# LayerNorm variance and inverse-sigma path moved to a row-major [32, 64] layout accumulated in PSUM, with group-norm centering scaled on the Vector engine only

A Trainium2 kernel in raw Bass, reviewed for correctness before it was run.

## The reference

~~~python
import numpy as np
import jax
import jax.numpy as jnp
def _softmax(x, axis=-1):
    return jax.nn.softmax(x, axis=axis)
def _gelu(x):
    return jax.nn.gelu(x, approximate=True)
def _silu(x):
    return jax.nn.silu(x)
def _sigmoid(x):
    return jax.nn.sigmoid(x)
def _layernorm(x, axis=-1, eps=1e-05):
    m = jnp.mean(x, axis=axis, keepdims=True)
    v = jnp.var(x, axis=axis, keepdims=True)
    return (x - m) / jnp.sqrt(v + eps)
def _scatter_add(tgt, idx, src, axis=0):
    return tgt.at[idx].add(src)
def _segment_sum(src, seg, n):
    return jax.ops.segment_sum(src, seg, n)
kernel_name = 'mk_conv_preact_d1_conv_nchw384_r4_08fc31'
def setup_inputs(seed: int=0):
    np.random.seed(seed)
    _w = jnp.asarray
    def _rec_inputs():
        import jax
        import jax.numpy as jnp
        _gk = jax.random.key(seed)
        x = -0.0002221 + 1 * jax.random.normal(jax.random.fold_in(_gk, 1), (16, 96, 16, 16), jnp.float32)
        return x
    x = _rec_inputs()
    def _L0_conv_setup():
        import jax, jax.numpy as jnp
        import numpy as np
        BANDLIMIT = 0.5
        STEP_SCALE = 1.0
        LN_EPS = 1e-05
        def _layernorm(x, g, b):
            mu = jnp.mean(x, axis=-1, keepdims=True)
            xc = x - mu
            inv = jax.lax.rsqrt(jnp.mean(xc * xc, axis=-1, keepdims=True) + LN_EPS)
            return xc * inv * g + b
        key = jax.random.key(seed)
        ks = jax.random.split(key, 12)
        B, C, H, W = (16, 96, 16, 16)
        P = 48
        x = jax.random.normal(ks[0], (B, C, H, W), dtype=jnp.float32)
        ln1_g = 1.0 + 0.1 * jax.random.normal(ks[1], (C,), dtype=jnp.float32)
        ln1_b = 0.1 * jax.random.normal(ks[2], (C,), dtype=jnp.float32)
        lam_re = -(0.3 + jax.random.uniform(ks[3], (P,), dtype=jnp.float32))
        lam_im = jnp.pi * jnp.arange(P, dtype=jnp.float32)
        Lambda = jnp.stack([lam_re, lam_im], axis=-1)
        Bmat = jax.random.normal(ks[4], (P, C, 2), dtype=jnp.float32) / np.sqrt(C)
        Cmat = jax.random.normal(ks[5], (C, P, 2), dtype=jnp.float32) / np.sqrt(P)
        D = jax.random.normal(ks[6], (C,), dtype=jnp.float32)
        log_step = jax.random.uniform(ks[7], (P,), dtype=jnp.float32, minval=float(np.log(0.001)), maxval=float(np.log(0.1)))
        ln2_g = 1.0 + 0.1 * jax.random.normal(ks[8], (C,), dtype=jnp.float32)
        ln2_b = 0.1 * jax.random.normal(ks[9], (C,), dtype=jnp.float32)
        W_enc = jax.random.normal(ks[10], (2 * C, C), dtype=jnp.float32) / np.sqrt(C)
        W_dec = jax.random.normal(ks[11], (C, C), dtype=jnp.float32) / np.sqrt(C)
        return {'x': x, 'ln1_g': ln1_g, 'ln1_b': ln1_b, 'Lambda': Lambda, 'Bmat': Bmat, 'Cmat': Cmat, 'D': D, 'log_step': log_step, 'ln2_g': ln2_g, 'ln2_b': ln2_b, 'W_enc': W_enc, 'W_dec': W_dec}
    _L0_conv_all = _L0_conv_setup()
    _L0_conv_in = {k: v for k, v in _L0_conv_all.items() if k in ('ln1_g', 'ln1_b', 'Lambda', 'Bmat', 'Cmat', 'D', 'log_step', 'ln2_g', 'ln2_b', 'W_enc', 'W_dec')}
    del _L0_conv_all
    return {'x': x, 'L0_conv_ln1_g': _L0_conv_in['ln1_g'], 'L0_conv_ln1_b': _L0_conv_in['ln1_b'], 'L0_conv_Lambda': _L0_conv_in['Lambda'], 'L0_conv_Bmat': _L0_conv_in['Bmat'], 'L0_conv_Cmat': _L0_conv_in['Cmat'], 'L0_conv_D': _L0_conv_in['D'], 'L0_conv_log_step': _L0_conv_in['log_step'], 'L0_conv_ln2_g': _L0_conv_in['ln2_g'], 'L0_conv_ln2_b': _L0_conv_in['ln2_b'], 'L0_conv_W_enc': _L0_conv_in['W_enc'], 'L0_conv_W_dec': _L0_conv_in['W_dec']}
def reference(x, L0_conv_ln1_g, L0_conv_ln1_b, L0_conv_Lambda, L0_conv_Bmat, L0_conv_Cmat, L0_conv_D, L0_conv_log_step, L0_conv_ln2_g, L0_conv_ln2_b, L0_conv_W_enc, L0_conv_W_dec):
    import jax
    import jax.numpy as jnp
    def _L0_conv_ref(x, ln1_g, ln1_b, Lambda, Bmat, Cmat, D, log_step, ln2_g, ln2_b, W_enc, W_dec):
        import jax, jax.numpy as jnp
        import numpy as np
        BANDLIMIT = 0.5
        STEP_SCALE = 1.0
        LN_EPS = 1e-05
        def _layernorm(x, g, b):
            mu = jnp.mean(x, axis=-1, keepdims=True)
            xc = x - mu
            inv = jax.lax.rsqrt(jnp.mean(xc * xc, axis=-1, keepdims=True) + LN_EPS)
            return xc * inv * g + b
        Bsz, C, H, W = x.shape
        u = x.reshape(Bsz, C, H * W).transpose(0, 2, 1)
        fx = _layernorm(u, ln1_g, ln1_b)
        res = fx
        lam = Lambda[..., 0] + 1j * Lambda[..., 1]
        Bc = Bmat[..., 0] + 1j * Bmat[..., 1]
        Cc = Cmat[..., 0] + 1j * Cmat[..., 1]
        step = STEP_SCALE * jnp.exp(log_step)
        freqs = step / STEP_SCALE * jnp.abs(Lambda[..., 1]) / (2.0 * jnp.pi)
        mask = (freqs < BANDLIMIT * 0.5).astype(Cc.dtype)
        Cc = Cc * mask
        lam_bar = jnp.exp(lam * step)
        B_bar = ((lam_bar - 1.0) / lam)[:, None] * Bc
        Bu = jnp.einsum('ph,blh->blp', B_bar, fx.astype(B_bar.dtype))
        lam_el = jnp.broadcast_to(lam_bar, Bu.shape)
        def binop(a, b):
            return (a[0] * b[0], b[0] * a[1] + b[1])
        _, xs = jax.lax.associative_scan(binop, (lam_el, Bu), axis=1)
        y = 2.0 * jnp.real(jnp.einsum('hp,blp->blh', Cc, xs)) + D * fx
        y = jax.nn.gelu(y, approximate=False) + res
        fy = _layernorm(y, ln2_g, ln2_b)
        z = fy @ W_enc.T
        z1, z2 = jnp.split(z, 2, axis=-1)
        z = z1 * jax.nn.gelu(z2, approximate=False)
        y = z @ W_dec.T + fy
        return y.transpose(0, 2, 1).reshape(Bsz, C, H, W)
    def _gn(v, G=32, eps=1e-05):
        B_, C_, H_, W_ = v.shape
        g = v.reshape(B_, G, C_ // G, H_, W_)
        m = jnp.mean(g, axis=(2, 3, 4), keepdims=True)
        s = jnp.var(g, axis=(2, 3, 4), keepdims=True)
        return ((g - m) / jnp.sqrt(s + eps)).reshape(v.shape)
    def _ln_c(v, eps=1e-06):
        m = jnp.mean(v, axis=1, keepdims=True)
        s = jnp.var(v, axis=1, keepdims=True)
        return (v - m) / jnp.sqrt(s + eps)
    def _ln_t(v, eps=1e-05):
        m = jnp.mean(v, axis=-1, keepdims=True)
        s = jnp.var(v, axis=-1, keepdims=True)
        return (v - m) / jnp.sqrt(s + eps)
    def _to_tokens(v):
        B_, C_, H_, W_ = v.shape
        return v.reshape(B_, C_, H_ * W_).transpose(0, 2, 1)
    def _from_tokens(t, like):
        B_, C_, H_, W_ = like.shape
        return t.transpose(0, 2, 1).reshape(B_, C_, H_, W_)
    x = x + _L0_conv_ref(_gn(x), L0_conv_ln1_g, L0_conv_ln1_b, L0_conv_Lambda, L0_conv_Bmat, L0_conv_Cmat, L0_conv_D, L0_conv_log_step, L0_conv_ln2_g, L0_conv_ln2_b, L0_conv_W_enc, L0_conv_W_dec)
    return x
_drawn_inputs = setup_inputs
def setup_inputs(seed=0):
    import zlib
    import numpy as np
    out = dict(_drawn_inputs(seed))
    spreads = {}
    factors = {}
    for name, (base, spread) in spreads.items():
        noise = np.random.default_rng([zlib.crc32(name.encode()), seed]).standard_normal(out[name].shape)
        drawn = base * np.exp(spread * noise) if base else spread * noise
        out[name] = jnp.asarray(drawn.astype(out[name].dtype))
    for name, factor in factors.items():
        out[name] = (out[name] * factor).astype(out[name].dtype)
    return out
~~~

## The kernel before

This version passed the check below.

Parts that the change does not touch are left out, as marked.

~~~python
from contextlib import ExitStack
import concourse.bass as bass
from concourse import mybir
import numpy as np
ALU = mybir.AluOpType
ACT = mybir.ActivationFunctionType
F32 = mybir.dt.float32
BF16 = mybir.dt.bfloat16
I32 = mybir.dt.int32
B, C, L = 16, 96, 256
P2 = 96
T = 8
NA = L // T
HB = B // 2
HC = HB * L
RC = HB * NA
TILE = 512
NT = HC // TILE
RT = TILE // RC
CH = 128
NCH = HC // CH
NPART = 3
SR = NPART * NCH
PV = (4, 2)
WARM = (9, 2, 6)
GROUP = 3
NGRP = GROUP * L
GN_EPS = 1e-5
LN_EPS = 1e-5
POWERS = list(range(T + 1)) + [2 * T, 4 * T, 8 * T, 16 * T]
NK = len(POWERS)
K16 = POWERS.index(2 * T)
NX = 6
NDBL = 4
TWO_PI_HI = 6.28125
TWO_PI_MID = 0.0019340515136718750
TWO_PI_LO = 2 * np.pi - TWO_PI_HI - TWO_PI_MID
PI_BELOW = 3.1415925
ROUND = 1.5 * 2.0 ** 23
RSQRT_SEED = float(0x5F1FFFF9)
RSQRT_SCALE = 64.0 / 9.0
(LR, LI, LS, RHO, NRHO, G1, B1, DD, G2, B2, ONE, KV) = range(12)
NS = KV + NK
(M_NM, M_GD, M_GV, M_P, M_ID, M_SW, M_B, M_BS, M_C, M_CS, M_B1, M_WD, M_WE) = [96 * i for i in range(13)]
NM = M_WE + 192
N_EARLY = M_SW
def s5_block(nc, x, small, mats, mask_in, out):
    ctx = ExitStack()
    with ctx:
        def sb(name, shape, dt=F32):
            return ctx.enter_context(nc.sbuf_tensor(name, shape, dt))
        def sem(name):
            return ctx.enter_context(nc.semaphore(name))
        xs = sb("xs", [C, B, L])
        gl = sb("gl", [C, 2, HC])
        xc = sb("xc", [C, 2, HC])
        sq = sb("sq", [C, 2, HC])
        fx = sb("fx", [C + 1, 2, HC])
        w = sb("w", [P2, 2, HC])
# ... lines 60 to 62 left out
        Z = sb("Z", [P2, 2, HB, NA])
        zz, gz, ost = w, y2, sq
        sm = sb("sm", [96, NS])
        mt = sb("mt", [96, NM])
        rotT = sb("rotT", [96, T, 96])
        rotX = sb("rotX", [96, 2, NX, 96])
        bst = sb("bst", [96, C + 1])
        bt1 = sb("bt1", [96, C])
        um = sb("um", [C + 1, T, 96])
        yl = sb("yl", [96, 2, T, 96])
        dm = sb("dm", [96, 96])
        pm = sb("pm", [96, B, 96])
        bcm = sb("bcm", [SR, NCH, 96], BF16)
        cmask = sb("cmask", [128, NCH + 128])
        idb = sb("idb", [128, 128], BF16)
        vecs = sb("vecs", [96, 3])
        db = sb("db", [96, 1])
        tb = sb("tb", [96, 20, NK])
        sc = sb("sc", [96, 21])
        st = sb("st", [C, B, 6])
        gn = sb("gn", [C, 2, 8, HB])
        gdev = sb("gdev", [C, 2, HB, 2])
        rs = sb("rs", [CH, 2, 4, NCH])
        parts = sb("parts", [CH, 2, NPART, NCH], BF16)
        rows = sb("rows", [SR, 2, CH], BF16)
        ps = ctx.enter_context(nc.psum_tensor("ps", [128, 8, TILE], F32))
        in_small, in_early, in_mats, in_mask = sem("in_small"), sem("in_early"), sem("in_mats"), sem("in_mask")
        in_x = [sem(f"in_x{k}") for k in range(4)]
        norm_steps = sem("norm_steps")
        par_steps = sem("par_steps")
        pool_chain = sem("pool_chain")
# ... lines 94 to 100 left out
        umat_done = sem("umat_done")
        um_ready = sem("um_ready")
        rotx_ready = sem("rotx_ready")
        yl_ready = sem("yl_ready")
        dm_ready = sem("dm_ready")
        bcm_ready = sem("bcm_ready")
        idb_ready = sem("idb_ready")
        vecs_done = sem("vecs_done")
        vecs_ready = sem("vecs_ready")
        ones_ready = sem("ones_ready")
        gn_stats = sem("gn_stats")
        gn_mean = sem("gn_mean")
        gn_dev = sem("gn_dev")
        gn_var = sem("gn_var")
        gn_copy = sem("gn_copy")
        gn_shift = sem("gn_shift")
        bias_done, bias_ready = sem("bias_done"), sem("bias_ready")
        pm_vec, pm_pool = sem("pm_vec"), sem("pm_pool")
        centered = [sem("centered1"), sem("centered2")]
        squared = [sem("squared1"), sem("squared2")]
        taken = [sem("taken1"), sem("taken2")]
        variance = [sem("variance1"), sem("variance2")]
        parts_ready = [sem("parts_ready1"), sem("parts_ready2")]
        turned = [sem("turned1"), sem("turned2")]
        inv_ready = [sem("inv_ready1"), sem("inv_ready2")]
        inv_bcast = [sem("inv_bcast1"), sem("inv_bcast2")]
        fx_ready, fy_ready = sem("fx_ready"), sem("fy_ready")
        u_done = sem("u_done")
        w_first = sem("w_first")
        w_local = [sem("w_local_a"), sem("w_local_b")]
# ... lines 131 to 156 left out
        (STEP, Y1, TH, RE, EXP, REC, NEG, T1, T2, T3, T4, CRE, CIM, DEN, ABSI, MASK, MR, MI, EXP1, REC1, POS) = range(21)
        def tbl(k, n=NK, at=0):
            return tb[:, k, at:at + n]
        def scol(k):
# ... lines 161 to 164 left out
        ZD = {(0, 0): (0, 0), (0, 1): (0, 2), (0, 2): (0, 1), (0, 3): (0, 3)} | {(1, i): (1, i) for i in range(NT)}
        block = ctx.enter_context(nc.Block())
        @block.sync
        def _(sp):
            for k in range(3):
                sp.dma_start(xs[:, 4 * k:4 * k + 4, :], x[:, 4 * k:4 * k + 4, :]).then_inc(in_x[k], 16)
            sp.dma_start(mt[:, N_EARLY:], mats[:, N_EARLY:]).then_inc(in_mats, 16)
            sp.dma_start(xs[:, 12:16, :], x[:, 12:16, :]).then_inc(in_x[3], 16)
            for n in range(2 * NT):
# ... lines 174 to 177 left out
            sp.wait_ge(stored, 16 * 2 * NT)
        @block.gpsimd
        def _(pool):
            n = [0]
            def chain(ins):
                n[0] += 1
                ins.then_inc(pool_chain, 1)
            def settle():
                pool.wait_ge(pool_chain, n[0])
            nc.gpsimd.memset(fx[96:97, :, :], 1.0).then_inc(ones_ready, 1)
            nc.gpsimd.memset(Z[:, :, :, 0:1], 0.0).then_inc(ones_ready, 1)
            pool.wait_ge(in_early, 16)
            for H in range(2):
                pool.wait_ge(gn_shift, H + 1)
                for k in range(PV[H], HB):
                    nc.gpsimd.tensor_scalar(pm[:, HB * H + k, :], m(M_P), gn[:, H, 5, k:k + 1], None,
                                            ALU.mult).then_inc(pm_pool, 1)
            pool.wait_ge(cos_ready, 1)
            nc.gpsimd.tensor_tensor(
                rotT[:, :, :], m(M_ID).unsqueeze(1).broadcast_to([96, T, 96]),
                tbl(COS, T).unsqueeze(2).broadcast_to([96, T, 96]), ALU.mult).then_inc(rotcos_ready, 1)
            pool.wait_ge(in_mats, 16)
            def combine(dst, mat_a, ca, mat_b, cb, n_mats):
                def mat(c):
                    return m(c).unsqueeze(1).broadcast_to([96, n_mats, 96])
                def coef(c):
                    return c.unsqueeze(2).broadcast_to([96, n_mats, 96])
                chain(nc.gpsimd.tensor_tensor(dst[:, 0], mat(mat_a), coef(ca), ALU.mult))
                chain(nc.gpsimd.tensor_tensor(dst[:, 1], mat(mat_b), coef(cb), ALU.mult))
                settle()
                return nc.gpsimd.tensor_tensor(dst[:, 0], dst[:, 0], dst[:, 1], ALU.add)
            def second_input(H):
                yv = y2[:, H, :].rearrange("c (m b) -> c b m", b=T)
                for i in (0, 2):
                    pool.wait_ge(gl_ready, NT * H + i + 1)
                    nc.gpsimd.tensor_tensor(
                        yv[:, RT * i:RT * (i + 1), :], cols(gl, H, i).rearrange("c (b m) -> c b m", b=RT),
                        cols(fx, H, i).rearrange("c (b m) -> c b m", b=RT), ALU.add).then_inc(y2_pool, 1)
            def residual(H):
                for i in range(NT):
                    pool.wait_ge(fy_ready, NT * H + i + 1)
                    nc.gpsimd.tensor_tensor(
                        cols(res, H, i), cols(fy, H, i),
                        xs[:, HB * H + 2 * i:HB * H + 2 * i + 2, :].rearrange("c n l -> c (n l)"),
                        ALU.add).then_inc(res_ready, 1)
            pool.wait_ge(tables_ready, 1)
            combine(rotX, M_ID, tbl(XCO, NX), M_SW, tbl(XSI, NX), NX).then_inc(rotx_ready, 1)
            combine(yl, M_C, tbl(CU, T), M_CS, tbl(SU, T), T).then_inc(yl_ready, 1)
# ... lines 226 to 230 left out
        @block.scalar
        def _(act):
            act.dma_start(sm[:, :], small).then_inc(in_small, 16)
            act.dma_start(mt[:, 0:N_EARLY], mats[:, 0:N_EARLY]).then_inc(in_early, 16)
            act.dma_start(cmask[:, :], mask_in).then_inc(in_mask, 16)
            act.wait_ge(in_mask, 16)
            nc.scalar.activation(idb[:, :], cmask[:, NCH:], ACT.Copy).then_inc(idb_ready, 1)
            nc.scalar.activation(bcm[:, :, :], cmask[0:SR, 0:NCH].unsqueeze(2).broadcast_to([SR, NCH, 96]),
                                 ACT.Copy).then_inc(bcm_ready, 1)
            act.wait_ge(angles_ready, 1)
            nc.scalar.activation(tbl(SIN), tbl(RED), ACT.Sin).then_inc(sines_ready, 1)
            nc.scalar.activation(tbl(SH), tbl(RED), ACT.Sin, scale=0.5).then_inc(sines_ready, 1)
            def group_bias(H):
                act.wait_ge(bias_done, H + 1)
                nc.scalar.activation(gn[:, H, 7, 0:HB], bank(1, 2 * H + 1)[0:96, HB:2 * HB],
                                     ACT.Copy).then_inc(bias_ready, 1)
            def evacuate_batch(H, n, t, func, ready):
                act.wait_ge(centered[0], HB * H + 2 * (n // 2) + 2)
                if n == 0:
                    act.wait_ge(bias_ready, H + 1)
                nc.scalar.activation(
                    t[:, H, :].rearrange("c (b n a) -> c n b a", b=T, n=HB)[:, n],
                    bank(H, n // 2)[0:96, L * (n % 2):L * (n % 2 + 1)].rearrange("c (a b) -> c b a", b=T),
                    func, bias=gn[:, H, 7, n:n + 1]).then_inc(ready, 1)
            def centered_values(H, first, last):
                for n in range(first, last):
                    evacuate_batch(H, n, xc, ACT.Identity, taken[0])
            def squares(H, first, last):
                for n in range(first, last):
                    evacuate_batch(H, n, sq, ACT.Square, squared[0])
            def evacuate(H):
                act.wait_ge(vecs_ready, 1)
                for i in range(NT):
                    act.wait_ge(centered[1], NT * H + i + 1)
                    nc.scalar.activation(cols(sq, H, i), bank(H, i)[0:96, :], ACT.Square,
                                         bias=vecs[:, 2:3]).then_inc(squared[1], 1)
                    nc.scalar.activation(cols(xc, H, i), bank(H, i)[0:96, :], ACT.Identity,
                                         bias=vecs[:, 2:3]).then_inc(taken[1], 1)
            def first_state(H):
                act.wait_ge(u_done, NT * H + 1)
                nc.scalar.activation(rcols(w, H, 0), bank(H, 0)[0:96, 0:RC], ACT.Copy).then_inc(w_first, 1)
            def seed(H):
                act.wait_ge(z_sum, (1 + NDBL) * H + 1)
                nc.scalar.activation(
                    Z[:, H, :, 1:], bank(H, NT - 1)[0:96, 0:RC].rearrange("p (n a) -> p n a", a=NA)[:, :, 1:],
                    ACT.Copy).then_inc(z_seed, 1)
            def gelu_y(H):
                for i in range(NT):
# ... lines 279 to 294 left out
            nc.scalar.activation(um[:, 0:5, :], bank(0, 2)[0:97, 0:480].rearrange("c (b j) -> c b j", j=96),
                                 ACT.Copy).then_inc(um_ready, 1)
            nc.scalar.activation(um[:, 5:8, :], bank(0, 3)[0:97, 0:288].rearrange("c (b j) -> c b j", j=96),
                                 ACT.Copy).then_inc(um_ready, 1)
            squares(1, 2, HB)
            centered_values(1, 2, HB)
            act.wait_ge(vecs_done, 1)
            nc.scalar.activation(vecs[:, :], bank(1, 1)[0:96, 0:3], ACT.Copy).then_inc(vecs_ready, 1)
            act.wait_ge(ones_ready, 2)
            first_state(0)
# ... lines 305 to 315 left out
        def _(pe):
# ... lines 317 to 336 left out
            def group_bias(H):
                pe.wait_ge(gn_shift, H + 1)
                mm(bank(1, 2 * H + 1)[0:96, HB:2 * HB], m(M_P), gn[:, H, 6, 0:HB]).then_inc(bias_done, 1)
            def warm_up(count):
                for _ in range(count):
                    mm(bank(0, 3)[0:96, 0:96], m(M_P), m(M_P))
            def center_batch(H, n):
                if n < PV[H]:
                    pe.wait_ge(pm_vec, PV[0] * H + n + 1)
                else:
                    pe.wait_ge(pm_pool, (HB - PV[0]) * H + n - PV[H] + 1)
                mm(bank(H, n // 2)[0:96, L * (n % 2):L * (n % 2 + 1)], pm[:, HB * H + n, :],
                   xs[:, HB * H + n, :]).then_inc(centered[0], 1)
            def center(H, i):
                mm(bank(H, i)[0:96, :], m(M_P), cols(y2, H, i)).then_inc(centered[1], 1)
            def variances(k, H):
                if k:
                    pe.wait_ge(taken[1], NT * H + 1)
                    order = range(NCH)
                else:
                    pe.wait_ge(taken[0], HB * H + 2)
                    order = [*range(0, NCH, 2), *range(1, NCH, 2)]
                for at, j in enumerate(order):
                    if k and j % NT == 0:
                        pe.wait_ge(squared[1], NT * H + j // NT + 1)
                    elif not k and at % (NCH // 2) == 0:
                        pe.wait_ge(squared[0], HB * H + HB // 2 * (j + 1))
                    last = mm(bank(H, 0)[0:CH, j:j + 1], sq[:, H, CH * j:CH * (j + 1)], s(ONE))
                last.then_inc(variance[k], 1)
            def turn(k, H):
                pe.wait_ge(parts_ready[k], H + 1)
                mm(bank(H, 0)[0:SR, CH:2 * CH], parts[:, H].rearrange("t p j -> t (p j)"),
                   idb[:, :]).then_inc(turned[k], 1)
            def broadcast(k, H):
                pe.wait_ge(inv_ready[k], H + 1)
                for i in range(NT):
                    if k == 0:
                        pe.wait_ge(taken[0], HB * H + 2 * (i + 1))
                        if H == 0 and i >= 2:
                            pe.wait_ge(um_ready, i - 1)
                        if H == 1 and i == 1:
                            pe.wait_ge(vecs_ready, 1)
                    else:
                        pe.wait_ge(taken[1], NT * H + i + 1)
                    for j in range(TILE // CH):
                        last = mm(bank(H, i)[0:96, CH * j:CH * (j + 1)], bcm[:, TILE // CH * i + j, :], rows[:, H, :])
                    last.then_inc(inv_bcast[k], 1)
            def inputs(H, i):
                pe.wait_ge(fx_ready, NT * H + i + 1)
                for j in range(RT):
                    b = RT * i + j
                    last = mm(bank(H, i)[0:96, RC * j:RC * (j + 1)], um[:, b, :], rcols(fx, H, b, 97))
                last.then_inc(u_done, 1)
            def seed_sum(H):
                pe.wait_ge(w_local[H], T - 1)
# ... lines 392 to 409 left out
            def outputs(H, i):
                for j in range(RT):
                    b = RT * i + j
                    pe.wait_ge(w_ready[H], b + 1)
                    last = mm(bank(H, i)[0:96, RC * j:RC * (j + 1)], yl[:, 0, b, :], rcols(w, H, b),
                              start=False, stop=(j == RT - 1))
                last.then_inc(y_done, 1)
            def encode(H, i):
                if H == 0:
                    pe.wait_ge(fy_ready, (2, 4, 4, 4)[i])
                    if i == 2:
                        pe.wait_ge(taken[1], NT + 3)
                    if i == 3:
                        pe.wait_ge(taken[1], 2 * NT)
                        pe.wait_ge(inv_ready[1], 2)
                else:
                    pe.wait_ge(fy_ready, NT + i + 1)
                    pe.wait_ge(out_ready, (1, 2, 3, 4)[i])
                mm(bank(*Z1[H, i])[0:96, :], m(M_WE), cols(fy, H, i))
                mm(bank(*Z2[H, i])[0:96, :], m(M_WE + 96), cols(fy, H, i)).then_inc(enc_done, 1)
            def decode(H, i):
                pe.wait_ge(zz_ready, NT * H + i + 1)
                mm(bank(*ZD[H, i])[0:96, :], m(M_WD), cols(zz, H, i)).then_inc(dec_done, 1)
            pe.wait_ge(in_early, 16)
            warm_up(WARM[0])
            group_mean(0)
            warm_up(WARM[1])
            group_variance(0)
            warm_up(WARM[2])
            center_batch(0, 0)
            group_bias(0)
            for n in range(1, 6):
                center_batch(0, n)
            group_mean(1)
            center_batch(0, 6)
            center_batch(0, 7)
            group_variance(1)
            center_batch(1, 0)
            group_bias(1)
            center_batch(1, 1)
            variances(0, 0)
            for n in range(2, HB):
                if n == 6:
                    pe.wait_ge(bias_ready, 2)
                center_batch(1, n)
            pe.wait_ge(taken[0], HB)
            pe.wait_ge(bst_ready, 1)
            pe.wait_ge(rot_ready, T)
            mm(bank(0, 2)[0:97, 0:480], bst[:, :], rotT[:, 0:5, :])
            mm(bank(0, 3)[0:97, 0:288], bst[:, :], rotT[:, 5:8, :]).then_inc(umat_done, 1)
            pe.wait_ge(idb_ready, 1)
            turn(0, 0)
            variances(0, 1)
            pe.wait_ge(bcm_ready, 1)
            broadcast(0, 0)
            pe.wait_ge(taken[0], HB + 4)
            mm(bank(1, 1)[0:96, 0:1], m(M_WE), s(B2))
            mm(bank(1, 1)[0:96, 1:2], m(M_WE + 96), s(B2))
            mm(bank(1, 1)[0:96, 2:3], m(M_P), s(B1)).then_inc(vecs_done, 1)
            pe.wait_ge(ones_ready, 1)
            for i in range(NT):
                inputs(0, i)
            pe.wait_ge(dm_ready, 1)
            for i in range(NT - 1):
                direct(0, i)
            turn(0, 1)
            broadcast(0, 1)
            seed_sum(0)
            for i in range(NT):
                inputs(1, i)
                doubling(0, i)
            direct(0, NT - 1)
# ... lines 482 to 486 left out
            seed_sum(1)
            pe.wait_ge(y2_pool, 2)
            pe.wait_ge(y2_vec, 2)
            for i in range(NT):
                center(0, i)
                doubling(1, i)
            variances(1, 0)
            direct(1, NT - 1)
            for i in range(NT):
                outputs(1, i)
                if i == 1:
                    turn(1, 0)
            broadcast(1, 0)
            pe.wait_ge(y2_pool, 4)
            pe.wait_ge(y2_vec, 4)
            for i in range(NT):
                center(1, i)
            for i in range(NT - 1):
                encode(0, i)
            variances(1, 1)
            decode(0, 0)
            decode(0, 1)
            turn(1, 1)
            encode(0, 3)
            decode(0, 2)
            decode(0, 3)
            broadcast(1, 1)
            encode(1, 0)
            encode(1, 1)
# ... lines 516 to 520 left out
            decode(1, 3)
        @block.vector
        def _(dve):
            def stt(o, a, sca, b, op0, op1):
                return nc.vector.scalar_tensor_tensor(out=o, in0=a, scalar=sca, in1=b, op0=op0, op1=op1)
            def scaled(o, a, s1, s2, op0, op1=None):
                if s2 is None:
                    return nc.vector.tensor_scalar(o, a, s1, None, op0)
                return nc.vector.tensor_scalar(o, a, s1, s2, op0, op1)
            class Steps:
# ... lines 531 to 535 left out
                def settle(self):
                    dve.wait_ge(self.done, self.count)
                def next_stt(self, *a):
                    self.settle()
                    self.add(stt(*a))
                def next_ts(self, *a):
                    self.settle()
                    self.add(scaled(*a))
                def next_tt(self, *a):
                    self.settle()
                    self.add(nc.vector.tensor_tensor(*a))
# ... lines 547 to 558 left out
            def parameters():
# ... lines 560 to 586 left out
                par.settle()
                scaled(tbl(RED), tbl(ANG), PI_BELOW, -PI_BELOW, ALU.min, ALU.max).then_inc(angles_ready, 1)
                yield
                yield from expm1(tbl(EXM), tbl(TMP), tbl(XK))
                dve.wait_ge(sines_ready, 2)
                par.next_tt(tbl(SH2), tbl(SH), tbl(SH), ALU.mult)
                par.add(scaled(tbl(NSS), tbl(SIN), s(RHO), None, ALU.mult))
# ... lines 594 to 599 left out
                par.settle()
                scaled(tbl(COS), tbl(CM1), 1.0, None, ALU.add).then_inc(cos_ready, 1)
                par.add(nc.vector.tensor_tensor(scol(T3), tbl(RSIN, 1, 1), s(LI), ALU.mult))
                par.add(stt(scol(DEN), s(LI), s(LI), scol(T2), ALU.mult, ALU.add))
                yield
                dve.wait_ge(cos_ready, 1)
                par.next_tt(scol(T1), tbl(EXM, 1, 1), tbl(COS, 1, 1), ALU.mult)
                par.add(nc.vector.reciprocal(scol(DEN), scol(DEN)))
# ... lines 608 to 617 left out
                yield
                dve.wait_ge(in_mats, 16)
                par.next_ts(bt1[:, :], m(M_BS), scol(CIM), None, ALU.mult)
                yield
# ... lines 622 to 625 left out
                par.settle()
                nc.vector.reduce_sum(bst[:, C:C + 1], bt1[:, :], axis=mybir.AxisListType.X).then_inc(bst_ready, 1)
                yield
                dve.wait_ge(rotcos_ready, 1)
                for b in range(T):
                    stt(rotT[:, b, :], m(M_SW), tbl(NSS, 1, b), rotT[:, b, :],
                        ALU.mult, ALU.add).then_inc(rot_ready, 1)
                    yield
            def output_tables():
# ... lines 635 to 655 left out
                par.settle()
                nc.vector.tensor_tensor(db[:, :], s(DD), s(B1), ALU.mult).then_inc(tables_ready, 1)
                yield
                scaled(dm[:, :], m(M_ID), s(DD), None, ALU.mult).then_inc(dm_ready, 1)
                yield
            input_steps, output_steps = parameters(), output_tables()
            def go_on(steps, count):
                for _ in range(count):
                    next(steps, None)
            def parameter_steps(count):
                go_on(input_steps, count)
            def statistics(H, q):
                if q % 4 == 0:
                    dve.wait_ge(in_x[2 * H + q // 4], 16)
                nc.vector.bn_stats(st[:, HB * H + q, :], xs[:, HB * H + q, :]).then_inc(gn_stats, 1)
            def inverse_root(y, v, t, u, between=lambda j: None):
                norm.next_ts(y.bitcast(I32), v.bitcast(I32), -0.5, RSQRT_SEED, ALU.mult, ALU.add)
                between(0)
# ... lines 674 to 685 left out
                norm.next_stt(y, u, 5.0, y, ALU.add, ALU.mult)
            def group_norm(H, between=lambda j: None, after=lambda: None):
                var, t, u, scale, shift = [gn[:, H, k, 0:HB] for k in (0, 1, 2, 5, 6)]
                dve.wait_ge(gn_mean, H + 1)
                pair = bank(1, 2 * H)[0:96, 0:2 * HB]
                nc.vector.tensor_copy(gdev[:, H].rearrange("c n e -> c (n e)"), pair).then_inc(gn_copy, 1)
                dve.wait_ge(gn_copy, H + 1)
                gd = gdev[:, H].rearrange("c n e -> c (n e)")
                nc.vector.tensor_tensor(gd, gd, gd, ALU.mult).then_inc(gn_dev, 1)
                after()
                dve.wait_ge(gn_var, H + 1)
                norm.add(scaled(var, bank(1, 2 * H + 1)[0:96, 0:HB], RSQRT_SCALE, RSQRT_SCALE * GN_EPS,
                                ALU.mult, ALU.add))
                inverse_root(scale, var, t, u, between)
                norm.settle()
                nc.vector.tensor_tensor(shift, bank(1, 2 * H)[0:96, 2 * HB:3 * HB], scale,
                                        ALU.mult).then_inc(gn_shift, 1)
            def scale_centering(H, n):
                nc.vector.tensor_scalar(pm[:, HB * H + n, :], m(M_P), gn[:, H, 5, n:n + 1], None,
                                        ALU.mult).then_inc(pm_vec, 1)
            def inverse_sigma(k, H, between=lambda j: None):
                y, v, t, u = [rs[:, H, j, :] for j in range(4)]
                dve.wait_ge(variance[k], H + 1)
                norm.add(scaled(v, bank(H, 0)[0:CH, 0:NCH], RSQRT_SCALE / C, RSQRT_SCALE * LN_EPS,
                                ALU.mult, ALU.add))
                between(-1)
                inverse_root(y, v, t, u, between)
                between(7)
                hi, mid, lo = [parts[:, H, p, :] for p in range(NPART)]
                norm.next_ts(hi, y, 1.0, None, ALU.mult)
                between(8)
                norm.next_tt(t, y, hi, ALU.subtract)
                between(9)
                norm.next_ts(mid, t, 1.0, None, ALU.mult)
                between(10)
                norm.settle()
                nc.vector.tensor_tensor(lo, t, mid, ALU.subtract).then_inc(parts_ready[k], 1)
                between(11)
                dve.wait_ge(turned[k], H + 1)
                nc.vector.tensor_copy(rows[:, H, :], bank(H, 0)[0:SR, CH:2 * CH]).then_inc(inv_ready[k], 1)
            def scale_tile(k, H, i, dst, gain, ready):
                dve.wait_ge(inv_bcast[k], NT * H + i + 1)
                stt(cols(dst, H, i), cols(xc, H, i), gain, bank(H, i)[0:96, :],
                    ALU.mult, ALU.mult).then_inc(ready, 1)
            def scan(H, b):
                dve.wait_ge(u_done, NT * H + b // RT + 1)
                if b == 1:
                    dve.wait_ge(w_first, H + 1)
                else:
                    dve.wait_ge(w_local[H], b - 1)
                stt(rcols(w, H, b), rcols(w, H, b - 1), tbl(RK, 1, 1),
                    bank(H, b // RT)[0:96, RC * (b % RT):RC * (b % RT + 1)],
                    ALU.mult, ALU.add).then_inc(w_local[H], 1)
            def doubled(H, k):
                d = 2 ** (k + 1)
                dve.wait_ge(z_sum, (1 + NDBL) * H + k + 2)
                o = bank(H, NT - 1)[0:96, 0:RC].rearrange("p (n a) -> p n a", a=NA)
                zd = Z[:, H, :, d:]
                nc.vector.tensor_tensor(zd, zd, o[:, :, d:], ALU.add).then_inc(z_ready, 1)
            def carry(H, b):
                dve.wait_ge(z_ready, NDBL * (H + 1))
                stt(rcols(w, H, b), Z[:, H].rearrange("p n a -> p (n a)"), tbl(RK, 1, b), rcols(w, H, b),
                    ALU.mult, ALU.add).then_inc(w_ready[H], 1)
            def gate(H, i):
                dve.wait_ge(gz_ready, NT * H + i + 1)
                stt(cols(zz, H, i), bank(*Z1[H, i])[0:96, :], vecs[:, 0:1], cols(gz, H, i),
                    ALU.add, ALU.mult).then_inc(zz_ready, 1)
            def finish(H, i):
                dve.wait_ge(dec_done, NT * H + i + 1)
                dve.wait_ge(res_ready, NT * H + i + 1)
                stt(cols(ost, H, i), bank(*ZD[H, i])[0:96, :], s(B2), cols(res, H, i),
                    ALU.add, ALU.add).then_inc(out_ready, 1)
            dve.wait_ge(in_small, 16)
            parameter_steps(6)
            for q in range(HB):
                statistics(0, q)
                parameter_steps(1)
            dve.wait_ge(in_early, 16)
            parameter_steps(2)
            group_norm(0, lambda j: parameter_steps(1), lambda: (statistics(1, 0), parameter_steps(1)))
            for n in range(PV[0]):
                scale_centering(0, n)
            for q in range(1, HB):
                statistics(1, q)
                parameter_steps(1)
            group_norm(1, lambda j: parameter_steps(1), lambda: parameter_steps(3))
            for n in range(PV[1]):
                scale_centering(1, n)
            parameter_steps(99)
            def second_input(H, i):
                dve.wait_ge(gl_ready, NT * H + i + 1)
                yv = y2[:, H, :].rearrange("c (m b) -> c b m", b=T)
                nc.vector.tensor_tensor(
                    yv[:, RT * i:RT * (i + 1), :], cols(gl, H, i).rearrange("c (b m) -> c b m", b=RT),
                    cols(fx, H, i).rearrange("c (b m) -> c b m", b=RT), ALU.add).then_inc(y2_vec, 1)
            inverse_sigma(0, 0, lambda j: go_on(output_steps, 1))
            go_on(output_steps, 99)
            for i in range(NT):
                scale_tile(0, 0, i, fx, s(G1), fx_ready)
            inverse_sigma(0, 1, lambda j: scan(0, (j + 1) // 2 + 1) if j in (0, 2, 4, 6, 8, 10, 11) else None)
            scale_tile(0, 1, 0, fx, s(G1), fx_ready)
            for i in range(NT):
                if i < NT - 1:
                    scale_tile(0, 1, i + 1, fx, s(G1), fx_ready)
                doubled(0, i)
            for b in range(T):
# ... lines 792 to 801 left out
            for i in range(NT):
                if i == 2:
                    second_input(1, 3)
                scale_tile(1, 0, i, fy, s(G2), fy_ready)
            dve.wait_ge(vecs_ready, 1)
            inverse_sigma(1, 1, lambda j: gate(0, j // 3 - 1) if j in (3, 6, 9) else None)
            gate(0, 3)
# ... lines 809 to 813 left out
            finish(0, 3)
            scale_tile(1, 1, 2, fy, s(G2), fy_ready)
            scale_tile(1, 1, 3, fy, s(G2), fy_ready)
            gate(1, 0)
            gate(1, 1)
# ... lines 819 to 823 left out
            finish(1, 3)
def mode_rows(a):
    return np.concatenate([a, a])
def constants():
    eye = np.eye(96, dtype=np.float32)
    groups = np.kron(np.eye(96 // GROUP), np.ones((GROUP, GROUP))).astype(np.float32)
    swap = np.roll(eye, 48, axis=1)
    rho = np.repeat(np.array([-1.0, 1.0], np.float32), 48)
    mask = np.zeros((128, NCH), np.float32)
    mask[np.arange(SR), np.arange(SR) % NCH] = 1.0
    masks = np.concatenate([mask, np.eye(128, dtype=np.float32)], 1)
    return (-groups / np.float32(2 * GROUP), groups * np.float32(L / 2 / NGRP), groups / np.float32(NGRP),
            eye - np.float32(1.0 / C), eye, swap, rho, masks)
def kernel(x, L0_conv_ln1_g, L0_conv_ln1_b, L0_conv_Lambda, L0_conv_Bmat, L0_conv_Cmat, L0_conv_D,
           L0_conv_log_step, L0_conv_ln2_g, L0_conv_ln2_b, L0_conv_W_enc, L0_conv_W_dec):
    import concourse.bacc as bacc
    from concourse.bass_utils import run_bass_kernel_spmd
    f = [np.ascontiguousarray(a) for a in (x, L0_conv_ln1_g, L0_conv_ln1_b, L0_conv_Lambda, L0_conv_Bmat,
                                           L0_conv_Cmat, L0_conv_D, L0_conv_log_step, L0_conv_ln2_g,
                                           L0_conv_ln2_b, L0_conv_W_enc, L0_conv_W_dec)]
    x, g1, b1, lam, bm, cm, dd, ls, g2, b2, we, wd = f
    minus_mean, means_weight, var_weight, center, eye, swap, rho, masks = constants()
    powers = np.tile(np.array(POWERS, np.float32), (96, 1))
    small = np.concatenate(
        [np.stack([mode_rows(lam[:, 0]), mode_rows(lam[:, 1]), mode_rows(ls), rho, -rho, g1, b1, dd, g2, b2,
                   np.ones(96, np.float32)], 1),
         powers], 1)
    b_own = np.concatenate([bm[:, :, 0], bm[:, :, 1]])
    b_swapped = np.concatenate([bm[:, :, 1], bm[:, :, 0]])
    c_own = np.concatenate([cm[:, :, 0].T, cm[:, :, 1].T])
    c_swapped = np.concatenate([cm[:, :, 1].T, cm[:, :, 0].T])
    mats = np.concatenate([minus_mean, means_weight, var_weight, center, eye, swap, b_own, b_swapped, c_own, c_swapped,
                           np.tile(b1, (96, 1)), wd.T, we.T], 1)
    arrays = {
        "x_dram": x.reshape(B, C, L),
        "small_dram": np.ascontiguousarray(small),
        "mats_dram": np.ascontiguousarray(mats),
        "mask_dram": masks,
    }
    nc = bacc.Bacc("TRN2", target_bir_lowering=False, num_devices=1)
    aps = {k: nc.dram_tensor(k, a.shape, mybir.dt.from_np(a.dtype), kind="ExternalInput").ap()
           for k, a in arrays.items()}
    out = nc.dram_tensor("out_dram", (B, C, L), F32, kind="ExternalOutput").ap()
    s5_block(nc, aps["x_dram"].rearrange("n c l -> c n l"), aps["small_dram"], aps["mats_dram"], aps["mask_dram"],
             out.rearrange("n c l -> c n l"))
    r = run_bass_kernel_spmd(nc, [arrays], core_ids=[0])
    return r.results[0]["out_dram"].reshape(B, C, 16, 16)
~~~

## The change

Each LayerNorm's channel sums of squares are now accumulated as a [32, 64] block. Thirty-two matmuls, each with a sliding window of a one-hot column matrix as stationary operand, place one 64-token chunk on its own row, so the inverse root comes out in the layout that the broadcast matmul needs. The transposing matmul through `idb` and the copy into `rows` disappear, and the three bf16 parts are written straight to three 32-partition blocks of `parts`. The variance matmuls are cut into four steps that interleave with the second half's centering, all `pm` scaling moves from Pool to the Vector engine, and the warm-up counts are trimmed.

~~~diff
--- before.py
+++ after.py
@@ -16,14 +16,13 @@
 RC = HB * NA
 TILE = 512
 NT = HC // TILE
 RT = TILE // RC
-CH = 128
+CH = 64
 NCH = HC // CH
 NPART = 3
 SR = NPART * NCH
-PV = (4, 2)
-WARM = (9, 2, 6)
+WARM = (6, 1, 5)
 GROUP = 3
 NGRP = GROUP * L
 GN_EPS = 1e-5
 LN_EPS = 1e-5
@@ -38,12 +37,14 @@
 PI_BELOW = 3.1415925
 ROUND = 1.5 * 2.0 ** 23
 RSQRT_SEED = float(0x5F1FFFF9)
 RSQRT_SCALE = 64.0 / 9.0
-(LR, LI, LS, RHO, NRHO, G1, B1, DD, G2, B2, ONE, KV) = range(12)
+(LR, LI, LS, RHO, NRHO, G1, B1, DD, G2, B2, KV) = range(11)
 NS = KV + NK
 (M_NM, M_GD, M_GV, M_P, M_ID, M_SW, M_B, M_BS, M_C, M_CS, M_B1, M_WD, M_WE) = [96 * i for i in range(13)]
-NM = M_WE + 192
+M_Z = M_WE + 192
+ZW = 2 * NCH - 1
+NM = M_Z + ZW
 N_EARLY = M_SW
 def s5_block(nc, x, small, mats, mask_in, out):
     ctx = ExitStack()
     with ctx:
@@ -72,20 +73,19 @@
         yl = sb("yl", [96, 2, T, 96])
         dm = sb("dm", [96, 96])
         pm = sb("pm", [96, B, 96])
         bcm = sb("bcm", [SR, NCH, 96], BF16)
-        cmask = sb("cmask", [128, NCH + 128])
-        idb = sb("idb", [128, 128], BF16)
+        cmask = sb("cmask", [SR, NCH])
         vecs = sb("vecs", [96, 3])
         db = sb("db", [96, 1])
         tb = sb("tb", [96, 20, NK])
         sc = sb("sc", [96, 21])
         st = sb("st", [C, B, 6])
         gn = sb("gn", [C, 2, 8, HB])
         gdev = sb("gdev", [C, 2, HB, 2])
-        rs = sb("rs", [CH, 2, 4, NCH])
-        parts = sb("parts", [CH, 2, NPART, NCH], BF16)
-        rows = sb("rows", [SR, 2, CH], BF16)
+        rs = sb("rs", [NCH, 2, 4, CH])
+        midc = sb("midc", [NCH, 2, CH], BF16)
+        parts = sb("parts", [SR, 2, CH], BF16)
         ps = ctx.enter_context(nc.psum_tensor("ps", [128, 8, TILE], F32))
         in_small, in_early, in_mats, in_mask = sem("in_small"), sem("in_early"), sem("in_mats"), sem("in_mask")
         in_x = [sem(f"in_x{k}") for k in range(4)]
         norm_steps = sem("norm_steps")
@@ -103,9 +103,8 @@
         rotx_ready = sem("rotx_ready")
         yl_ready = sem("yl_ready")
         dm_ready = sem("dm_ready")
         bcm_ready = sem("bcm_ready")
-        idb_ready = sem("idb_ready")
         vecs_done = sem("vecs_done")
         vecs_ready = sem("vecs_ready")
         ones_ready = sem("ones_ready")
         gn_stats = sem("gn_stats")
@@ -114,15 +113,13 @@
         gn_var = sem("gn_var")
         gn_copy = sem("gn_copy")
         gn_shift = sem("gn_shift")
         bias_done, bias_ready = sem("bias_done"), sem("bias_ready")
-        pm_vec, pm_pool = sem("pm_vec"), sem("pm_pool")
+        pm_ready = sem("pm_ready")
         centered = [sem("centered1"), sem("centered2")]
         squared = [sem("squared1"), sem("squared2")]
         taken = [sem("taken1"), sem("taken2")]
         variance = [sem("variance1"), sem("variance2")]
-        parts_ready = [sem("parts_ready1"), sem("parts_ready2")]
-        turned = [sem("turned1"), sem("turned2")]
         inv_ready = [sem("inv_ready1"), sem("inv_ready2")]
         inv_bcast = [sem("inv_bcast1"), sem("inv_bcast2")]
         fx_ready, fy_ready = sem("fx_ready"), sem("fy_ready")
         u_done = sem("u_done")
@@ -185,14 +182,8 @@
             def settle():
                 pool.wait_ge(pool_chain, n[0])
             nc.gpsimd.memset(fx[96:97, :, :], 1.0).then_inc(ones_ready, 1)
             nc.gpsimd.memset(Z[:, :, :, 0:1], 0.0).then_inc(ones_ready, 1)
-            pool.wait_ge(in_early, 16)
-            for H in range(2):
-                pool.wait_ge(gn_shift, H + 1)
-                for k in range(PV[H], HB):
-                    nc.gpsimd.tensor_scalar(pm[:, HB * H + k, :], m(M_P), gn[:, H, 5, k:k + 1], None,
-                                            ALU.mult).then_inc(pm_pool, 1)
             pool.wait_ge(cos_ready, 1)
             nc.gpsimd.tensor_tensor(
                 rotT[:, :, :], m(M_ID).unsqueeze(1).broadcast_to([96, T, 96]),
                 tbl(COS, T).unsqueeze(2).broadcast_to([96, T, 96]), ALU.mult).then_inc(rotcos_ready, 1)
@@ -233,10 +224,9 @@
             act.dma_start(sm[:, :], small).then_inc(in_small, 16)
             act.dma_start(mt[:, 0:N_EARLY], mats[:, 0:N_EARLY]).then_inc(in_early, 16)
             act.dma_start(cmask[:, :], mask_in).then_inc(in_mask, 16)
             act.wait_ge(in_mask, 16)
-            nc.scalar.activation(idb[:, :], cmask[:, NCH:], ACT.Copy).then_inc(idb_ready, 1)
-            nc.scalar.activation(bcm[:, :, :], cmask[0:SR, 0:NCH].unsqueeze(2).broadcast_to([SR, NCH, 96]),
+            nc.scalar.activation(bcm[:, :, :], cmask[:, :].unsqueeze(2).broadcast_to([SR, NCH, 96]),
                                  ACT.Copy).then_inc(bcm_ready, 1)
             act.wait_ge(angles_ready, 1)
             nc.scalar.activation(tbl(SIN), tbl(RED), ACT.Sin).then_inc(sines_ready, 1)
             nc.scalar.activation(tbl(SH), tbl(RED), ACT.Sin, scale=0.5).then_inc(sines_ready, 1)
@@ -340,34 +330,23 @@
             def warm_up(count):
                 for _ in range(count):
                     mm(bank(0, 3)[0:96, 0:96], m(M_P), m(M_P))
             def center_batch(H, n):
-                if n < PV[H]:
-                    pe.wait_ge(pm_vec, PV[0] * H + n + 1)
-                else:
-                    pe.wait_ge(pm_pool, (HB - PV[0]) * H + n - PV[H] + 1)
+                pe.wait_ge(pm_ready, HB * H + n + 1)
                 mm(bank(H, n // 2)[0:96, L * (n % 2):L * (n % 2 + 1)], pm[:, HB * H + n, :],
                    xs[:, HB * H + n, :]).then_inc(centered[0], 1)
             def center(H, i):
                 mm(bank(H, i)[0:96, :], m(M_P), cols(y2, H, i)).then_inc(centered[1], 1)
-            def variances(k, H):
-                if k:
-                    pe.wait_ge(taken[1], NT * H + 1)
-                    order = range(NCH)
-                else:
-                    pe.wait_ge(taken[0], HB * H + 2)
-                    order = [*range(0, NCH, 2), *range(1, NCH, 2)]
-                for at, j in enumerate(order):
-                    if k and j % NT == 0:
-                        pe.wait_ge(squared[1], NT * H + j // NT + 1)
-                    elif not k and at % (NCH // 2) == 0:
-                        pe.wait_ge(squared[0], HB * H + HB // 2 * (j + 1))
-                    last = mm(bank(H, 0)[0:CH, j:j + 1], sq[:, H, CH * j:CH * (j + 1)], s(ONE))
-                last.then_inc(variance[k], 1)
-            def turn(k, H):
-                pe.wait_ge(parts_ready[k], H + 1)
-                mm(bank(H, 0)[0:SR, CH:2 * CH], parts[:, H].rearrange("t p j -> t (p j)"),
-                   idb[:, :]).then_inc(turned[k], 1)
+            def variances(k, H, i):
+                if i == 0:
+                    pe.wait_ge(taken[k], NT * H + 1 if k else HB * H + 2)
+                pe.wait_ge(squared[k], NT * H + i + 1 if k else HB * H + 2 * (i + 1))
+                for j in range(NCH // NT):
+                    r = NCH // NT * i + j if k else NT * j + i
+                    last = mm(bank(H, 0)[0:NCH, 0:CH], m(M_Z + NCH - 1 - r, NCH), sq[:, H, CH * r:CH * (r + 1)],
+                              start=(i + j == 0), stop=(i == NT - 1 and j == NCH // NT - 1))
+                if i == NT - 1:
+                    last.then_inc(variance[k], 1)
             def broadcast(k, H):
                 pe.wait_ge(inv_ready[k], H + 1)
                 for i in range(NT):
                     if k == 0:
@@ -378,9 +357,9 @@
                             pe.wait_ge(vecs_ready, 1)
                     else:
                         pe.wait_ge(taken[1], NT * H + i + 1)
                     for j in range(TILE // CH):
-                        last = mm(bank(H, i)[0:96, CH * j:CH * (j + 1)], bcm[:, TILE // CH * i + j, :], rows[:, H, :])
+                        last = mm(bank(H, i)[0:96, CH * j:CH * (j + 1)], bcm[:, TILE // CH * i + j, :], parts[:, H, :])
                     last.then_inc(inv_bcast[k], 1)
             def inputs(H, i):
                 pe.wait_ge(fx_ready, NT * H + i + 1)
                 for j in range(RT):
@@ -443,24 +422,26 @@
             group_mean(1)
             center_batch(0, 6)
             center_batch(0, 7)
             group_variance(1)
+            pe.wait_ge(in_mats, 16)
+            variances(0, 0, 0)
             center_batch(1, 0)
             group_bias(1)
             center_batch(1, 1)
-            variances(0, 0)
-            for n in range(2, HB):
-                if n == 6:
+            for i in range(1, NT):
+                variances(0, 0, i)
+                if i == NT - 1:
                     pe.wait_ge(bias_ready, 2)
-                center_batch(1, n)
+                center_batch(1, 2 * i)
+                center_batch(1, 2 * i + 1)
             pe.wait_ge(taken[0], HB)
             pe.wait_ge(bst_ready, 1)
             pe.wait_ge(rot_ready, T)
             mm(bank(0, 2)[0:97, 0:480], bst[:, :], rotT[:, 0:5, :])
             mm(bank(0, 3)[0:97, 0:288], bst[:, :], rotT[:, 5:8, :]).then_inc(umat_done, 1)
-            pe.wait_ge(idb_ready, 1)
-            turn(0, 0)
-            variances(0, 1)
+            for i in range(NT):
+                variances(0, 1, i)
             pe.wait_ge(bcm_ready, 1)
             broadcast(0, 0)
             pe.wait_ge(taken[0], HB + 4)
             mm(bank(1, 1)[0:96, 0:1], m(M_WE), s(B2))
@@ -471,9 +452,8 @@
                 inputs(0, i)
             pe.wait_ge(dm_ready, 1)
             for i in range(NT - 1):
                 direct(0, i)
-            turn(0, 1)
             broadcast(0, 1)
             seed_sum(0)
             for i in range(NT):
                 inputs(1, i)
@@ -489,25 +469,24 @@
             pe.wait_ge(y2_vec, 2)
             for i in range(NT):
                 center(0, i)
                 doubling(1, i)
-            variances(1, 0)
+            for i in range(NT):
+                variances(1, 0, i)
             direct(1, NT - 1)
             for i in range(NT):
                 outputs(1, i)
-                if i == 1:
-                    turn(1, 0)
             broadcast(1, 0)
             pe.wait_ge(y2_pool, 4)
             pe.wait_ge(y2_vec, 4)
             for i in range(NT):
                 center(1, i)
             for i in range(NT - 1):
                 encode(0, i)
-            variances(1, 1)
+            for i in range(NT):
+                variances(1, 1, i)
             decode(0, 0)
             decode(0, 1)
-            turn(1, 1)
             encode(0, 3)
             decode(0, 2)
             decode(0, 3)
             broadcast(1, 1)
@@ -701,29 +680,28 @@
                 nc.vector.tensor_tensor(shift, bank(1, 2 * H)[0:96, 2 * HB:3 * HB], scale,
                                         ALU.mult).then_inc(gn_shift, 1)
             def scale_centering(H, n):
                 nc.vector.tensor_scalar(pm[:, HB * H + n, :], m(M_P), gn[:, H, 5, n:n + 1], None,
-                                        ALU.mult).then_inc(pm_vec, 1)
+                                        ALU.mult).then_inc(pm_ready, 1)
             def inverse_sigma(k, H, between=lambda j: None):
                 y, v, t, u = [rs[:, H, j, :] for j in range(4)]
                 dve.wait_ge(variance[k], H + 1)
-                norm.add(scaled(v, bank(H, 0)[0:CH, 0:NCH], RSQRT_SCALE / C, RSQRT_SCALE * LN_EPS,
+                norm.add(scaled(v, bank(H, 0)[0:NCH, 0:CH], RSQRT_SCALE / C, RSQRT_SCALE * LN_EPS,
                                 ALU.mult, ALU.add))
                 between(-1)
                 inverse_root(y, v, t, u, between)
                 between(7)
-                hi, mid, lo = [parts[:, H, p, :] for p in range(NPART)]
-                norm.next_ts(hi, y, 1.0, None, ALU.mult)
+                norm.next_ts(parts[0:NCH, H, :], y, 1.0, None, ALU.mult)
                 between(8)
-                norm.next_tt(t, y, hi, ALU.subtract)
+                norm.next_tt(t, y, parts[0:NCH, H, :], ALU.subtract)
                 between(9)
-                norm.next_ts(mid, t, 1.0, None, ALU.mult)
+                norm.next_ts(midc[:, H, :], t, 1.0, None, ALU.mult)
+                norm.add(scaled(parts[NCH:2 * NCH, H, :], t, 1.0, None, ALU.mult))
                 between(10)
                 norm.settle()
-                nc.vector.tensor_tensor(lo, t, mid, ALU.subtract).then_inc(parts_ready[k], 1)
+                nc.vector.tensor_tensor(parts[2 * NCH:SR, H, :], t, midc[:, H, :],
+                                        ALU.subtract).then_inc(inv_ready[k], 1)
                 between(11)
-                dve.wait_ge(turned[k], H + 1)
-                nc.vector.tensor_copy(rows[:, H, :], bank(H, 0)[0:SR, CH:2 * CH]).then_inc(inv_ready[k], 1)
             def scale_tile(k, H, i, dst, gain, ready):
                 dve.wait_ge(inv_bcast[k], NT * H + i + 1)
                 stt(cols(dst, H, i), cols(xc, H, i), gain, bank(H, i)[0:96, :],
                     ALU.mult, ALU.mult).then_inc(ready, 1)
@@ -760,17 +738,17 @@
             for q in range(HB):
                 statistics(0, q)
                 parameter_steps(1)
             dve.wait_ge(in_early, 16)
-            parameter_steps(2)
-            group_norm(0, lambda j: parameter_steps(1), lambda: (statistics(1, 0), parameter_steps(1)))
-            for n in range(PV[0]):
+            statistics(1, 0)
+            group_norm(0, lambda j: parameter_steps(1), lambda: (statistics(1, 1), parameter_steps(1)))
+            for n in range(HB):
                 scale_centering(0, n)
-            for q in range(1, HB):
+            for q in range(2, HB):
                 statistics(1, q)
                 parameter_steps(1)
             group_norm(1, lambda j: parameter_steps(1), lambda: parameter_steps(3))
-            for n in range(PV[1]):
+            for n in range(HB):
                 scale_centering(1, n)
             parameter_steps(99)
             def second_input(H, i):
                 dve.wait_ge(gl_ready, NT * H + i + 1)
@@ -828,38 +806,38 @@
     eye = np.eye(96, dtype=np.float32)
     groups = np.kron(np.eye(96 // GROUP), np.ones((GROUP, GROUP))).astype(np.float32)
     swap = np.roll(eye, 48, axis=1)
     rho = np.repeat(np.array([-1.0, 1.0], np.float32), 48)
-    mask = np.zeros((128, NCH), np.float32)
+    z = np.zeros((96, ZW), np.float32)
+    z[:, NCH - 1] = 1.0
+    mask = np.zeros((SR, NCH), np.float32)
     mask[np.arange(SR), np.arange(SR) % NCH] = 1.0
-    masks = np.concatenate([mask, np.eye(128, dtype=np.float32)], 1)
     return (-groups / np.float32(2 * GROUP), groups * np.float32(L / 2 / NGRP), groups / np.float32(NGRP),
-            eye - np.float32(1.0 / C), eye, swap, rho, masks)
+            eye - np.float32(1.0 / C), eye, swap, z, rho, mask)
 def kernel(x, L0_conv_ln1_g, L0_conv_ln1_b, L0_conv_Lambda, L0_conv_Bmat, L0_conv_Cmat, L0_conv_D,
            L0_conv_log_step, L0_conv_ln2_g, L0_conv_ln2_b, L0_conv_W_enc, L0_conv_W_dec):
     import concourse.bacc as bacc
     from concourse.bass_utils import run_bass_kernel_spmd
     f = [np.ascontiguousarray(a) for a in (x, L0_conv_ln1_g, L0_conv_ln1_b, L0_conv_Lambda, L0_conv_Bmat,
                                            L0_conv_Cmat, L0_conv_D, L0_conv_log_step, L0_conv_ln2_g,
                                            L0_conv_ln2_b, L0_conv_W_enc, L0_conv_W_dec)]
     x, g1, b1, lam, bm, cm, dd, ls, g2, b2, we, wd = f
-    minus_mean, means_weight, var_weight, center, eye, swap, rho, masks = constants()
+    minus_mean, means_weight, var_weight, center, eye, swap, z, rho, mask = constants()
     powers = np.tile(np.array(POWERS, np.float32), (96, 1))
     small = np.concatenate(
-        [np.stack([mode_rows(lam[:, 0]), mode_rows(lam[:, 1]), mode_rows(ls), rho, -rho, g1, b1, dd, g2, b2,
-                   np.ones(96, np.float32)], 1),
+        [np.stack([mode_rows(lam[:, 0]), mode_rows(lam[:, 1]), mode_rows(ls), rho, -rho, g1, b1, dd, g2, b2], 1),
          powers], 1)
     b_own = np.concatenate([bm[:, :, 0], bm[:, :, 1]])
     b_swapped = np.concatenate([bm[:, :, 1], bm[:, :, 0]])
     c_own = np.concatenate([cm[:, :, 0].T, cm[:, :, 1].T])
     c_swapped = np.concatenate([cm[:, :, 1].T, cm[:, :, 0].T])
     mats = np.concatenate([minus_mean, means_weight, var_weight, center, eye, swap, b_own, b_swapped, c_own, c_swapped,
-                           np.tile(b1, (96, 1)), wd.T, we.T], 1)
+                           np.tile(b1, (96, 1)), wd.T, we.T, z], 1)
     arrays = {
         "x_dram": x.reshape(B, C, L),
         "small_dram": np.ascontiguousarray(small),
         "mats_dram": np.ascontiguousarray(mats),
-        "mask_dram": masks,
+        "mask_dram": mask,
     }
     nc = bacc.Bacc("TRN2", target_bir_lowering=False, num_devices=1)
     aps = {k: nc.dram_tensor(k, a.shape, mybir.dt.from_np(a.dtype), kind="ExternalInput").ap()
            for k, a in arrays.items()}
~~~

## The check

The check is the build for the chip, then a run in the instruction-level simulator with its race detector on. The run must end, and the outputs must be finite and agree with the reference within bounds. The ways it can end:

A. it passes
B. a data race: two accesses to the same memory (SBUF, PSUM or DRAM) that nothing orders, a PSUM bank conflict among them
C. a semaphore race: a wait that different increments can meet, or an increment or clear that is not ordered with a wait and can change what the wait sees
D. deadlock or hang: instructions wait on each other for ever, whether the build finds the cycle, the simulator stops, or the run times out
E. NaN or inf turns up in an output or on the way
F. wrong values: finite, but they differ from the reference by more than the check allows
G. a read of memory that was never written or still holds another tile's data, or an access out of bounds
H. the build refuses the kernel: no space, an operand or instruction that the hardware rules do not allow, or a check of the builder such as low-precision accumulation
I. the chip stops the program with an error

## The review, before the run

Sizes: `CH = 64`, `NCH = 32`, `SR = 96`, `ZW = 63`, `M_Z = 1344`, `NM = 1407`. The host concatenation also totals 1344 + 63 columns.

**One-hot window.** `m(M_Z + NCH - 1 - r, NCH)` takes z columns 31-r to 62-r. The ones column 31 lands at local column r. Offsets run from 0 to 31, so the last column read is 62. Row r receives chunk r's sum and every other row adds zero.

**Chunk order.** For k=0, `sq` is laid out as b*256 + n*32 + a. A 64-column chunk r then holds batches 2(r%4) and 2(r%4)+1. For k=0, `r = NT * j + i` gives r%4 = i, matching the wait for `HB * H + 2 * (i + 1)`. For k=1, r = 8i + j stays in tile i. ACT may still be writing other batches' columns, but they are disjoint, as before.

**PSUM accumulation.** `start` is set only at i=j=0 and `stop` only at i=3, j=7. For (0,0), the matmuls interleaved are `center_batch(1, ·)` and `group_bias(1)`, all in `bank(1, ·)`, so nothing clears bank(0,0). The other three groups are issued without interruption. Bank(H,0) is free first: `taken` and `squared` both cover its two batches or its tile.

**Bank reuse.** The DVE read of `bank(H, 0)[0:NCH, 0:CH]` is counted in `norm`. It is settled before `lo` raises `inv_ready`, which `broadcast` awaits. `center_batch(1, 2)` overwrites the bias in bank(1,1), but squared >= 2 already follows ACT's `group_bias(0)`. `center_batch(1, 6)` still follows `bias_ready` 2. Bank(1,2) is covered by gn_shift >= 2 in `group_bias(1)`.

**parts.** hi, mid and lo fill partitions 0-31, 32-63 and 64-95. `norm.settle()` precedes `lo`, so `inv_ready` implies all three. Both inputs of each two-input op start at partition 0, which `midc` exists to ensure; only outputs move quadrant. Rewriting at k=1 follows `variance[1]`, which is later on PE than `broadcast(0, H)`. The mask `p % NCH == r` sums the three parts correctly.

**pm_ready.** There are sixteen in-order DVE increments, and the waits are `HB * H + n + 1`.

**Pool's lost `in_early` wait.** Pool now reads `m(M_ID)` after only `cos_ready`. DVE runs 6 + 8 = 14 parameter steps before its own `in_early` wait, so the COS step must come later than that. The old kernel bounds this. Pool then raised `rotcos_ready` only after gn_shift 2, and DVE had taken 6+8+2+1+7+7+3+7 = 41 steps by then. Because it did not deadlock, the `rotcos_ready` wait lies in step 42 or later. Only a handful of steps separate COS from it, so COS is far past step 14 and the order is transitive through DVE.

**Deadlock.** `variances(0, 0, 0)` now precedes PE's `group_bias(1)`. ACT must therefore reach two squares and two centered values of H=0 without waiting on `group_bias(1)`. That part of ACT's order is not shown. The old split wait at squared 4, then 8, behind taken >= 2 suggests the first pair is evacuated early. DVE's `group_norm(1)` needs only `group_mean(1)` and `group_variance(1)`, both earlier on PE. Removing `turned` removes a wait from DVE. `encode(0, 3)` needs `inv_ready[1]` 2, which, of the gates, depends only on those for tiles 0-2.

**Space and names.** `bcm` grows to 6 KiB and `rs` to 2 KiB per partition, against roughly 185 KiB in all, under the usable 208 KiB given on the Trainium skill page "SBUF — State Buffer". `ONE`, `idb`, `rows` and `turned` have no visible remaining use. The width argument of `m` rests on a definition not shown.

**Numerics.** There is the same fp32 sum, the same inverse root and the same three-way bf16 split. `z` is loaded, and `in_mats` is waited on before first use.

The place deserving least trust is the early `variances(0, 0, 0)` against the unseen ACT order.

A 85%, B 4%, C 1%, D 4%, E 1%, F 2%, G 1%, H 2%, I 0%

Forecast: A

## The result

The version passed the check.

## Why

The version passed, so no deadlock, reported race or wrong value arose in that run. The code explains the riskiest places as follows.

**One accumulation group over 32 matmuls.** Every variance matmul writes the whole [32, 64] block: one row gets a chunk's sums and the other 31 add zero. The flags are `start=(i + j == 0), stop=(i == NT - 1 and j == NCH // NT - 1)`, one start per group. For (0, 0) the group stays open while `center_batch(1, ...)` and `group_bias(1)` run, but those write `bank(1, ...)`. The Trainium skill's page "PSUM — Partial Sum Buffer" says a first matmul clears written-bits only in its own bank and quadrants. On a chip, a start at each `j == 0` would make each step discard the rows before it, leaving finite wrong values (not run).

**Chunk against wait.** For k = 0, `sq` holds batch n of block b at column 256b + 32n. With `r = NT * j + i`, chunk r covers batches 2i and 2i + 1, and the wait is `HB * H + 2 * (i + 1)`. Using the k = 1 formula there would read batches whose squares the wait does not cover (not run).

**Window.** `m(M_Z + NCH - 1 - r, NCH)` starts at z column 31 - r. The column of ones, 31, lands on row r, and the last column read is 62 of 63.

**Reuse of banks.** The step i = 3 wait on squared >= 8, together with `pe.wait_ge(taken[0], HB)`, means both ACT readers of banks (0, 2) and (0, 3) are done before the `rotT` matmuls overwrite them. The step i = 0 wait on squared >= 2 already puts ACT's `group_bias(0)` before `center_batch(1, 2)` overwrites its source.

**Three parts, one semaphore.** `norm.settle()` precedes the subtract that raises `inv_ready`, so one increment covers hi, mid and lo. It also covers DVE's read of `bank(H, 0)[0:NCH, 0:CH]`, which `broadcast` relies on; `encode(0, 3)`, whose banks are not printed, waits on `inv_ready` too. Without that settle, `midc` would be read with no printed wait ordering the read after its write (not run).

**Pool without its own `in_early` wait.** DVE takes 14 parameter steps before its `in_early` wait. In the earlier version Pool raised `rotcos_ready` only after gn_shift 2, and that version passed, so DVE's wait on it comes after all steps issued up to there. The printed `between` uses at j = 0, 2, 3, 4 and 6 imply at least five calls per `inverse_root`. That gives at least 6 + 8 + 2 + 1 + 5 + 7 + 3 + 5 = 37 steps. Between `cos_ready` and that wait stand four printed yields and fourteen unprinted lines. If each such line yields at most once, `cos_ready` comes after step 14, and so after DVE's wait.

**Early variances on PE.** In PE order `variances(0, 0, 0)` stands before `group_bias(1)`. It needs ACT to finish two squares and two copies of the first half without waiting on `bias_done` 2. ACT's order there is not printed; the pass shows that no cycle closed.

The evidence does not settle whether the change is faster, nor the margin of the numerical comparison.

## On a chip

No chip run is shown, so real timing and speed are open. The Trainium skill's page "VectorE: DVE Perf Modes" describes a hang for Vector instructions whose two SBUF inputs start in different quadrants; by the code, the lo subtract avoids it, because `t` and `midc[:, H, :]` both start at partition 0.

## The review in hindsight

The forecast was right. The deciding steps were the chunk algebra, "For k=0, `r = NT * j + i` gives r%4 = i", matched to the wait, and the finding that only `bank(1, ·)` is written while the (0, 0) group is open. The `parts` argument is also sound: one settle before lo makes `inv_ready` stand for all three blocks.

There are two small weaknesses. The count of "41 steps" takes seven `between` calls per `inverse_root` as given, and "only a handful of steps" between COS and the `rotcos_ready` wait was not bounded. The printed uses at j = 0, 2, 3, 4 and 6, with the number of unprinted lines, give a looser bound that still suffices under one yield per line.

The review also cleared the reuse of `bank(H, 0)` and bank(1,1), but did not say why the `rotT` matmuls may overwrite banks (0, 2) and (0, 3). Of the semaphores of ACT's two readers, their printed waits name only `taken`; the squares are covered by the squared >= 8 wait in the last `variances(0, 0, i)` step.

Naming `variances(0, 0, 0)` against ACT's order as the least certain place was fair, since the printed code could not close it.

## What to carry to other kernels

When a matmul group is split into steps and other work is slotted between them, check that one start flag covers the whole group and that nothing between them starts a group in the same bank and quadrants. When data is cut into new chunks, recompute which producer steps each chunk touches and compare that number with its wait. When an engine loses a direct wait, find the remaining chain through another engine and count where the signal is raised. When one semaphore replaces several handshakes, check that its increment covers every write and every PSUM read it now stands for.
